# A change to a kernel

A Trainium2 kernel in raw Bass. Each change is traced through the code before it is run; then its result is given, and at the end why.

## The inputs

From the reference program:

~~~python
kernel_name = 'mk_decoder_preln_d1_seqx_r4_f8b758'
~~~

The reference program's inputs, by name, type and shape:

~~~text
x: float32 [16, 128, 256]
ctx_512: float32 [16, 128, 128]
L0_attn_w_qkv: float32 [3072, 256]
L0_attn_w_proj: float32 [256, 1024]
L0_attn_b_proj: float32 [256]
L0_xattn_Wq: float32 [256, 1024]
L0_xattn_Wk: float32 [128, 1024]
L0_xattn_Wv: float32 [128, 1024]
L0_xattn_Wo: float32 [1024, 256]
L0_xattn_bo: float32 [256]
L0_ffn_wi_w: float32 [1024, 256]
L0_ffn_wo_w: float32 [256, 1024]
L0_ffn_lora_As: float32 [8, 16, 256]
L0_ffn_lora_Bs: float32 [8, 1024, 16]
L0_ffn_top_k_indices: int32 [2]
L0_ffn_top_k_values: float32 [2]
~~~

## The kernel

This version passes the check below. Parts that the changes do not touch are left out, as marked.

~~~python
import numpy as np
import concourse.bass as bass
from concourse import mybir
from concourse.alu_op_type import AluOpType as ALU
F32 = mybir.dt.float32
F32R = mybir.dt.float32r
BF16 = mybir.dt.bfloat16
I16 = mybir.dt.int16
I32 = mybir.dt.int32
ACT = mybir.ActivationFunctionType
AX = mybir.AxisListType.X
P = 128
B, NT, D = 16, 128, 256
H, DH = 16, 64
E = H * DH
F = 1024
CTX = 128
RANK = 16
GB = 4
G = B // GB
TOK = GB * NT
KD = D // P
NP = H // 2
NF = F // P
NQ = 4
STEP = 256
QW = E // NQ
FIX = 4096.0
GROW = 1.0 + 2.0 ** -22
LOW = -(8.0 * FIX - 1.0)
EPS = 1e-5
def sbuf_map(nc):
    state = {"at": (nc.sbuf_base + 63) // 64 * 64}
    def place(name, shape, dtype, at=None):
        nbytes = int(np.prod(shape[1:])) * mybir.dt.size(dtype)
        nbytes = (nbytes + 31) // 32 * 32
        if at is None:
            at = state["at"]
            state["at"] = at + nbytes
        return nc.alloc_sbuf_tensor_at(name, list(shape), dtype, offset=at), at, at + nbytes
    return place, state
BLOCKS = 3 * NP
LAG = 3
def build(nc, x, ctxT, wqk, wv, wp, b_proj, wB, bo, wiT, wdT, lora_A, lora_AT, lora_BT, top_i, top_v, out):
    place, mem = sbuf_map(nc)
    def sb(name, shape, dtype, at=None):
        return place(name, shape, dtype, at)[0]
    x_sb = sb("x_sb", [P, B, D], F32)
    region_a = mem["at"]
    wqk_hi = sb("wqk_hi", [P, NP, KD, 2, P], F32R)
    wqk_lo, wqk_at, _ = place("wqk_lo", [P, NP, KD, 2, P], F32R)
# ... lines 52 to 64 left out
    xn = sb("xn", [P, GB, D], F32)
    xnT_hi = sb("xnT_hi", [P, KD, TOK], F32R)
    xnT_lo = sb("xnT_lo", [P, KD, TOK], F32R)
# ... lines 68 to 87 left out
    ident = sb("ident", [P, P], F32)
    ident_b = sb("ident_b", [P, P], BF16)
# ... lines 90 to 129 left out
    banks = [nc.alloc_psum_tensor(f"bank{i}", [P, 512], F32) for i in range(6)]
    pair = nc.alloc_psum_tensor("pair", [P, 1024], F32)
# ... lines 132 to 134 left out
    proj_ps = banks[2:4]
    s_ps = banks[4:6]
# ... lines 137 to 140 left out
    a_ps = (banks[2], banks[6], banks[3])
# ... lines 142 to 145 left out
    def sem(name):
        return nc.alloc_semaphore(name)
# ... lines 148 to 172 left out
    g_const, g_rstd = sem("g_const"), sem("g_rstd")
    idb = sem("idb")
    ln_bn, ln_mv, ln_xn, ln_T, ln_hi, ln_lo = (sem(n) for n in ("ln_bn", "ln_mv", "ln_xn", "ln_T", "ln_hi", "ln_lo"))
# ... lines 176 to 178 left out
    a_blk, a_sgn, a_ri, a_fx = sem("a_blk"), sem("a_sgn"), sem("a_ri"), sem("a_fx")
# ... lines 180 to 184 left out
    def wait(eng, s, value):
        if isinstance(value, int) and value <= 0:
            return
        eng.wait_ge(s, value)
    LOW_ORDER = (("qk", 1), ("qk", 2), ("v", 1), ("qk", 3), ("qk", 4), ("v", 2), ("p", 0), ("qk", 5), ("p", 1),
                 ("qk", 6), ("v", 3), ("p", 2), ("qk", 7), ("p", 3))
    def low_count(kind, i):
        return LOW_ORDER.index((kind, i)) + 1
    def low_part(kind, i):
        if kind == "p":
            return (w[:, 2 * i:2 * i + 2, :].rearrange("p a d -> p (a d)") for w in (wp_raw, wp_hi, wp_lo))
        if kind == "v":
            return (w[:, i, :, :].rearrange("p k c -> p (k c)") for w in (wv_raw, wv_hi, wv_lo))
        return (w[:, i, :, :, :].rearrange("p k a c -> p (k a c)") for w in (wqk_raw, wqk_hi, wqk_lo))
# ... lines 199 to 202 left out
    def opens_b(g, s):
        return isinstance(g, int) and g == 0 and s < LAG
    def merge_chunk(c):
        return slice(c // 2, c // 2 + 1), slice(TOK * (c % 2), TOK * (c % 2) + TOK)
    with nc.Block() as block:
        @block.sync
        def _(sp):
            def load_x(g):
                sp.dma_start(x_sb[:, g * GB:(g + 1) * GB, :],
                             x[g * GB:(g + 1) * GB].rearrange("b p d -> p b d")).then_inc(ld_x[g], 16)
# ... lines 213 to 230 left out
            sp.dma_start(wB_raw[:, :, :], wB).then_inc(ld_wB, 16)
            sp.wait_ge(a_blk, BLOCKS * (G - 1) + 18)
            sp.dma_start(cT_raw[:, :], ctxT[:, 0:TOK]).then_inc(ld_ctx, 16)
            sp.wait_ge(a_blk, BLOCKS * G)
            sp.dma_start(idx_sb[:, :], top_i.rearrange("(a k) -> a k", a=1)).then_inc(ld_idx, 16)
            for g in range(G):
# ... lines 237 to 266 left out
        def _(pool):
            def load_high(kind, i):
                if kind == "v":
                    nc.gpsimd.dma_start(wv_hi[:, i, :, :], wv[:, i, :, :]).then_inc(lh_v[i], 16)
                elif kind == "qk":
                    nc.gpsimd.dma_start(wqk_hi[:, i, :, :, :], wqk[:, i, :, :, :]).then_inc(lh_qk[i], 16)
                elif i == 0:
                    nc.gpsimd.dma_start(wp_hi[:, :, :], wp).then_inc(lh_wp, 16)
            def minus_high(lo, raw, hi, width):
                for c in range(0, width, STEP):
                    last = nc.gpsimd.tensor_tensor(lo[:, c:c + STEP], raw[:, c:c + STEP], hi[:, c:c + STEP].bitcast(F32),
                                                   ALU.subtract)
                return last
            def make_low(kind, i):
                raw_in, hi_in = {"qk": (ld_qk, lh_qk), "v": (ld_v, lh_v), "p": ((ld_wp,) * 4, (lh_wp,) * 4)}[kind]
                pool.wait_ge(raw_in[i], 16)
                if (kind, i) in LOW_ORDER[0:3]:
                    pool.wait_ge(w1_hi, low_count(kind, i))
                else:
                    pool.wait_ge(hi_in[i], 16)
                raw, hi, lo = low_part(kind, i)
                minus_high(lo, raw, hi, 512).then_inc(w_lo, 1)
            nc.gpsimd.memset(s_sgn[:, 0, :], 0.0).then_inc(g_warm, 1)
            nc.gpsimd.memset(ident[:, :], 0.0).then_inc(g_const, 1)
            nc.gpsimd.memset(mhalf[:, :], -0.5).then_inc(g_const, 1)
            nc.gpsimd.memset(growth[:, :], FIX * GROW).then_inc(g_const, 1)
            pool.wait_ge(g_const, 3)
            nc.gpsimd.affine_select(out=ident[:, :], in_=ident[:, :], compare_op=ALU.not_equal, fill=1.0,
                                    base=0, pattern=[[-1, P]], channel_multiplier=1).then_inc(g_const, 1)
            def first_inv_std():
                for j in range(2):
                    at = slice(2 * j, 2 * j + 2)
                    pool.wait_ge((ln_m0, ln_mv)[j], 1)
                    nc.gpsimd.tensor_scalar(veps[:, at], mv[:, at, 1], EPS, (FIX * GROW) ** -2.0, ALU.add,
                                            ALU.mult).then_inc(g_v0, 1)
                    pool.wait_ge(g_v0, j + 1)
                    nc.gpsimd.tensor_tensor(rstd[:, at], veps[:, at], mhalf[:, at], ALU.pow).then_inc(g_r0, 1)
                pool.wait_ge(g_r0, 2)
                nc.gpsimd.sem_inc(g_veps, 1)
                nc.gpsimd.sem_inc(g_rstd, 1)
            def inv_std(n, scaled=False):
                wait(pool, ln_mv, n + 1)
                nc.gpsimd.sem_inc(g_tick, 1)
                unit = (FIX * GROW) ** -2.0 if scaled else 1.0
                nc.gpsimd.tensor_scalar(veps[:, :], mv[:, :, 1], EPS, unit, ALU.add, ALU.mult).then_inc(g_veps, 1)
                wait(pool, g_veps, n + 1)
                nc.gpsimd.tensor_tensor(rstd[:, :], veps[:, :], mhalf[:, :], ALU.pow).then_inc(g_rstd, 1)
            def a_weights(n, half):
                wait(pool, a_rs, n + 1)
                wait(pool, a_p, n - 1)
                nc.gpsimd.tensor_tensor(rsc[:, half, :], rsum[:, half, :], growth[:, :], ALU.mult).then_inc(a_rsc, 1)
                wait(pool, a_T, n - 1)
                wait(pool, a_rsc, n + 1)
                nc.gpsimd.sem_inc(g_tick, 1)
                for t in range(8):
                    i = nc.gpsimd.tensor_scalar(p_int[:, half, t, :], e_sb[:, half, t, :], rsc[:, half, t:t + 1], -0.5,
                                                ALU.mult, ALU.add)
                i.then_inc(a_p, 1)
            def a_limited(g, j):
                wait(pool, a_z, 2 * (g - 1) + j + 1)
                if j == 1:
                    wait(pool, a_zi, 2 * (g - 1) + 1)
                nc.gpsimd.sem_inc(g_tick, 1)
                nc.gpsimd.tensor_scalar(near[:, :], raw_b[:, j * TOK:(j + 1) * TOK], 0.5, -0.5, ALU.min,
                                        ALU.max).then_inc(a_zn, 1)
            def a_add_rows(g, j):
                count = 2 * (g - 1) + j + 1
                wait(pool, a_zi, count)
                nc.gpsimd.sem_inc(g_tick, 1)
                nc.gpsimd.tensor_scalar(raw_b[:, j * TOK:(j + 1) * TOK], zi[:, j, :], LOW, 1.0 / FIX, ALU.max,
                                        ALU.mult).then_inc(a_zf, 1)
                wait(pool, a_zf, count)
                nc.gpsimd.sem_inc(g_tick, 1)
                for b in range(2):
                    xx = x_sb[:, bass.ds((g - 1) * GB + 2 * j + b, 1), :].rearrange("p a d -> p (a d)")
                    i = nc.gpsimd.tensor_tensor(xx, xx, raw_b[:, j * TOK + b * D:j * TOK + (b + 1) * D], ALU.add)
                i.then_inc(a_x, 1)
            def a_slot(g, s, first=False, last=False):
                if first and s == 4:
                    inv_std(g + 1, scaled=True)
                if not first and s == 1:
                    inv_std(g + 1, scaled=not last)
                if not (first and s == 0):
                    a_weights(NP * g + s - 1, (s - 1) % 2)
                if first and s == 5:
                    pool.wait_ge(ld_b, 16)
                    nc.gpsimd.tensor_scalar(bias_a[:, :], bias_a[:, :], FIX, 0.0, ALU.mult, ALU.add).then_inc(g_bias, 1)
                    pool.wait_ge(g_bias, 1)
                if not first and s == 3:
                    a_limited(g, 0)
                if not first and s == 4:
                    a_limited(g, 1)
                if not first and s in (4, 5):
                    a_add_rows(g, s - 4)
                if last and s == 6:
                    pool.wait_ge(ld_ctx, 16)
                    wait(pool, a_fx, BLOCKS * G - 1)
                    nc.gpsimd.tensor_copy(cT_hi[:, :], cT_raw[:, :]).then_inc(b_chi, 1)
                    pool.wait_ge(b_chi, 1)
                    minus_high(cT_lo, cT_raw, cT_hi, TOK).then_inc(b_clo, 1)
                if not first and s in (0, 2):
                    chunk = 2 * (g - 1) + s // 2
                    raw, hi, lo = (w[:, bass.ds(chunk, 1), :].rearrange("p a e -> p (a e)") for w in (wB_raw, wB_hi, wB_lo))
                    minus_high(lo, raw, hi, E).then_inc(wB_done, 1)
# ... lines 371 to 400 left out
            def b_weights(n, half):
                wait(pool, b_rs, n + 1)
                wait(pool, b_T, n - 1)
                nc.gpsimd.sem_inc(g_tick, 1)
                for t in range(8):
                    i = nc.gpsimd.tensor_scalar(p_f[:, half, t, :], e_sb[:, half, t, :], rsum[:, half, t:t + 1], 0.0, ALU.mult, ALU.add)
                i.then_inc(b_p, 1)
            def b_add_bias(g, j):
                if j == 0:
                    wait(pool, ln_xn, G + g + 1)
                    if isinstance(g, int):
                        pool.wait_ge(ld_bb, 16)
                nc.gpsimd.sem_inc(g_tick, 1)
                for b in range(2):
                    xx = x_sb[:, bass.ds(g * GB + 2 * j + b, 1), :].rearrange("p a d -> p (a d)")
                    i = nc.gpsimd.tensor_tensor(xx, xx, bias_b[:, :], ALU.add)
                i.then_inc(b_xb, 1)
            def b_add_rows(g, j):
                wait(pool, b_z, 2 * (g - 1) + j + 1)
                wait(pool, b_xb, 2 * g)
                nc.gpsimd.sem_inc(g_tick, 1)
                for b in range(2):
                    xx = x_sb[:, bass.ds((g - 1) * GB + 2 * j + b, 1), :].rearrange("p a d -> p (a d)")
                    i = nc.gpsimd.tensor_tensor(xx, xx, raw_b[:, j * TOK + b * D:j * TOK + (b + 1) * D], ALU.add)
                i.then_inc(b_x, 1)
            def merged_low(c):
                pool.wait_ge(m_hi, c + 1)
                kt, cols = merge_chunk(c)
                lo, raw, hi = (w[:, kt, cols].rearrange("p a f -> p (a f)") for w in (cw_lo, cw_raw, cw_hi))
                i = minus_high(lo, raw, hi, TOK)
                if c % 2 == 1:
                    i.then_inc(cw_done, 1)
            def b_slot(g, s, first=False, merging=False):
                if s == 4:
                    inv_std(G + g + 1)
# ... lines 436 to 475 left out
            for s in range(NP):
# ... lines 477 to 479 left out
                if s == 6:
# ... lines 481 to 485 left out
                    nc.gpsimd.tensor_tensor(laT[:, :, 96:P], la_raw[:, :, :], laT[:, :, 0:32].bitcast(F32),
                                            ALU.subtract).then_inc(cw_done, 1)
                    pool.wait_ge(ld_la0, 16 * 3)
                    nc.gpsimd.tensor_copy(la0[:, :], la0_raw[:, :]).then_inc(g_la0, 1)
                    pool.wait_ge(g_la0, 2)
                    nc.gpsimd.tensor_tensor(la0[32:64, :], la0_raw[32:64, :], la0[32:64, :].bitcast(F32),
                                            ALU.subtract).then_inc(g_la0, 1)
                    pool.wait_ge(g_la0, 3)
                if s == 3:
# ... lines 495 to 517 left out
        def _(pe):
            def split3(out_, w_pair, m_pair, first, last, **kw):
                (wh, wl), (mh, ml) = w_pair, m_pair
                pe.matmul(out_, wl, mh, start=first, stop=False, **kw)
                pe.matmul(out_, wh, ml, start=False, stop=False, **kw)
                return pe.matmul(out_, wh, mh, start=False, stop=last, **kw)
            pe.wait_ge(g_warm, 1)
            def keep_busy(count):
                for _ in range(count):
                    pe.matmul(o_ps[:, :], s_sgn[:, 0, 0:P], s_sgn[:, 0, :], start=True, stop=True)
            keep_busy(13)
            pe.wait_ge(g_const, 4)
            def normed_T(n, prev_reads):
                wait(pe, ln_xn, n + 1)
                for kt in range(KD):
                    prev_reads(kt)
                    for b in range(GB):
                        last = pe.transpose(proj_ps[kt][:, b * P:(b + 1) * P], xn[:, b, kt * P:(kt + 1) * P],
                                            ident[:, :])
                    last.then_inc(ln_T, 1)
            def a_block_free(g, m):
                s, kind = m // 3, m % 3
                n = NP * g + s
                if kind == 0 and s == 0:
                    wait(pe, ln_lo, 2 * g + 1)
                elif kind < 2 or n < LAG:
                    wait(pe, a_ri, BLOCKS * g + m - 2)
                if kind == 1:
                    wait(pe, a_oi, n - LAG)
                if kind == 2:
                    wait(pe, a_aT, n - LAG + 1)
            def a_block(g, m, weights):
                a_block_free(g, m)
                for kt in range(KD):
                    if m == 0 and kt == 1:
                        wait(pe, ln_lo, 2 * g + 2)
                    last = split3(a_ps[m % 3][:, :], [w[:, kt, :] for w in weights],
                                  [t[:, kt, :] for t in (xnT_hi, xnT_lo)], kt == 0, kt == KD - 1)
                last.then_inc(a_blk, 1)
            def a_rows(g, s):
                m = 3 * s + 2
                a_block_free(g, m)
                for i in range(2):
                    b = 2 * (s % 2) + i
                    for kt in range(KD):
                        last = split3(a_ps[2][:, i * QW:(i + 1) * QW],
                                      [t[:, kt, b * P:(b + 1) * P] for t in (xnT_hi, xnT_lo)],
                                      [w[:, s // 2, kt, :] for w in (wv_hi, wv_lo)], i == 0 and kt == 0, kt == KD - 1,
                                      skip_group_check=True)
                last.then_inc(a_blk, 1)
            def a_transpose(n, half):
                wait(pe, a_p, n + 1)
                wait(pe, a_aT, n)
                for t in range(8):
                    last = pe.transpose(t_ps[:, t * 64:(t + 1) * 64].bitcast(BF16),
                                        p_int[:, half, t, :].bitcast(BF16), ident_b[:, :])
                last.then_inc(a_T, 1)
            def quarters_of(n, p, step, done):
                for b in range(2):
                    for keys in range(2):
                        side = keys ^ step
                        for hh in range(2):
                            h0 = (2 * p + hh) * DH
                            at = slice(keys * DH, (keys + 1) * DH)
                            last = pe.matmul(o_pair[hh * DH:(hh + 1) * DH, side, b * P:(b + 1) * P],
                                             v_sb[at, 2 * side + b, h0:h0 + DH], aT_sb[at, GB * hh + 2 * side + b, :],
                                             start=step == 0 and b == 0, stop=step == 1, skip_group_check=True)
                last.then_inc(done, 1)
            def a_attend(n, p, v_count, step):
                if step == 0:
                    wait(pe, a_aT, n + 1)
                    wait(pe, a_fx, v_count)
                    wait(pe, a_oi, n)
                else:
                    wait(pe, a_half, n + 1)
                quarters_of(n, p, step, (a_half, a_av)[step])
            def a_last_attend(n, p, v_count):
                wait(pe, a_aT, n + 1)
                wait(pe, a_fx, v_count)
                wait(pe, a_oi, n)
                for b in range(GB):
                    for hh in range(2):
                        h0 = (2 * p + hh) * DH
                        last = pe.matmul(o_ps[hh * DH:(hh + 1) * DH, b * P:(b + 1) * P], v_sb[:, b, h0:h0 + DH],
                                         aT_sb[:, GB * hh + b, :], start=True, stop=True)
                last.then_inc(a_av, 1)
            def project_out(n, p, ready, done, weights, y_free, batches=range(GB)):
                wait(pe, ready, n + 1)
                if p == 0:
                    wait(pe, *y_free)
                for b in batches:
                    first = p == 0 and b % 2 == 0
                    last = split3(y_ps[b // 2][:, (b % 2) * D:(b % 2 + 1) * D],
                                  [t[:, b * P:(b + 1) * P] for t in (oT_hi, oT_lo)],
                                  [w[:, p, :] for w in weights], first, p == NP - 1, skip_group_check=True)
                if GB - 1 in batches:
                    last.then_inc(done, 1)
            def score_quarters(s, done):
                for b in range(GB):
                    for rows in range(2):
                        for hh in range(2):
                            at = b * P + rows * DH
                            last = pe.matmul(s_ps[hh][rows * DH:(rows + 1) * DH, b * P:(b + 1) * P],
                                             q_sb[hh * DH:(hh + 1) * DH, s % 2, at:at + DH],
                                             k_sb[hh * DH:(hh + 1) * DH, s % 2, b * P:(b + 1) * P],
                                             start=True, stop=True)
                            if b == GB - 1 and rows == 1:
                                last.then_inc(done, 1)
            def a_scores(n, s, blk):
                wait(pe, a_fx, blk)
                wait(pe, a_si, 2 * n)
                score_quarters(s, a_S)
            def a_slot(g, s, first=False):
                n = NP * g + s
                lagged = not (first and s < LAG)
                if first and s == LAG:
                    pe.wait_ge(idb, 1)
                if lagged:
                    if s == 0:
                        wait(pe, ln_lo, 2 * g + 2)
                    else:
                        wait(pe, a_ri, BLOCKS * g + 3 * s)
                    a_transpose(n - LAG, (s - LAG) % 2)
                def block(t, i):
                    if first and t > 0 and i == 0:
                        wait(pe, w_lo, low_count("qk", t))
                    a_block(g, 3 * t + i, [w[:, t, :, i, :] for w in (wqk_hi, wqk_lo)])
                if not (first and 0 < s <= LAG):
                    block(s, 0)
                block(s, 1)
                if first and s == 0:
                    wait(pe, w0_lo, 2)
                elif first and s % 2 == 0:
                    wait(pe, w_lo, low_count("v", s // 2))
                a_rows(g, s)
                if not (first and s <= LAG):
                    p = (s - LAG - 1) % NP
                    if first:
                        wait(pe, w_lo, low_count("p", p // 2))
                    project_out(n - LAG - 1, p, a_olo, a_pj, (wp_hi, wp_lo), (a_z, 2 * g))
                if s == NP - 1:
                    normed_T(g + 1, lambda kt: wait(pe, a_ri, BLOCKS * (g + 1) - 1 + kt))
                if lagged:
                    p = (s - LAG) % NP
                    gg = g if s >= LAG else g - 1
                    v_count = BLOCKS * gg + 6 * (p // 2) + 6
                    wait(pe, a_ri, BLOCKS * g + 3 * s + 2)
                    a_attend(n - LAG, p, v_count, 0)
                if first and s < LAG:
                    block(s + 1, 0)
                a_scores(n, s, BLOCKS * g + 3 * s + 2)
                if lagged:
                    a_attend(n - LAG, p, v_count, 1)
            for b in range(GB):
                wait(pe, *((ln_xn, 1) if b == GB - 1 else (ln_x0, b + 1)))
                for kt in range(KD):
                    last = pe.transpose(proj_ps[kt][:, b * P:(b + 1) * P], xn[:, b, kt * P:(kt + 1) * P], ident[:, :])
                    if b == GB - 1:
                        last.then_inc(ln_T, 1)
            keep_busy(5)
            pe.wait_ge(w0_lo, 1)
            for s in range(NP):
                a_slot(0, s, first=True)
            for g in range(1, G):
                for s in range(NP):
                    a_slot(g, s)
            pe.wait_ge(wB_done, 6)
            def b_block(g, s, what):
                n = NP * g + s
                if what == "q":
                    out_ = a_ps[0] if opens_b(g, s) else q_ps
                    wait(pe, ln_lo, 2 * (G + g) + 2)
                    if opens_b(g, s):
                        wait(pe, b_q, n)
                    else:
                        wait(pe, b_raw7, n - LAG)
                        if n == LAG:
                            pe.wait_ge(a_oi, NP * G)
                    for kt in range(KD):
                        last = split3(out_[:, :], [w[kt][:, s * P:(s + 1) * P] for w in (wq_hi, wq_lo)],
                                      [t[:, kt, :] for t in (xnT_hi, xnT_lo)], kt == 0, kt == KD - 1)
                elif what == "k":
                    out_ = a_ps[1] if opens_b(g, s) else k_ps
                    if opens_b(g, s):
                        wait(pe, a_oi, NP * G + s - LAG)
                    elif n == LAG:
# ... lines 704 to 721 left out
            def b_transpose(g, s, drain, merging):
# ... lines 723 to 729 left out
                for hh in range(2):
                    if s == 0:
                        wait(pe, ln_lo, 2 * (G + g) + (2 if drain else hh + 1))
                    if hh == 0:
                        wait(pe, b_pT0, n)
# ... lines 735 to 746 left out
            def b_attend_quarters(n, p, v_count, step):
                if step == 0:
                    wait(pe, b_pT, n + 1)
                    wait(pe, b_v, v_count)
                    wait(pe, b_q, n + LAG + 1)
                    wait(pe, b_k, n + LAG + 1)
                else:
                    wait(pe, b_half, n + 1)
                quarters_of(n, p, step, (b_half, b_av)[step])
            def b_scores_quarters(n, s):
                wait(pe, b_q, n + 1)
                wait(pe, b_k, n + 1)
                if n == 0:
                    pe.wait_ge(a_si, 2 * NP * G)
                wait(pe, b_e, n)
                score_quarters(s, b_S)
            def b_attend(n, p, v_count):
                wait(pe, b_pT, n + 1)
                wait(pe, b_v, v_count)
                wait(pe, b_raw, NP * G - LAG)
                wait(pe, b_olo, n)
                for b in range(GB):
                    for hh in range(2):
                        h0 = (2 * p + hh) * DH
                        last = pe.matmul(o_ps[hh * DH:(hh + 1) * DH, b * P:(b + 1) * P], v_sb[:, b, h0:h0 + DH],
                                         aT_sb[:, GB * hh + b, :], start=True, stop=True)
                last.then_inc(b_av, 1)
            def b_merge(c):
                if c == 0:
                    pe.wait_ge(g_la0, 3)
                    pe.wait_ge(g_lb, 4)
                kt, half = c // 2, c % 2
                pe.matmul(pT_ps[1][:, :], la0[:, kt * P:(kt + 1) * P], lb1T[0:96, half * TOK:(half + 1) * TOK],
                          start=True, stop=True).then_inc(m_mm, 1)
            def b_slot(g, s, first=False, drain=False, merging=False):
                n = NP * g + s
                lagged = not (first and s < LAG) and not (drain and s >= LAG)
                def transposes():
                    if opens_b(g, s):
                        if s == 0:
                            wait(pe, ln_lo, 2 * G + 2)
                        wait(pe, b_v, s)
                        a_transpose(NP * G + s - LAG, (s - LAG) % 2)
                    elif lagged:
                        b_transpose(g, s, drain, merging)
                def project(batches=range(GB)):
                    p = (s - LAG - 1) % NP
                    if first and s <= LAG:
                        project_out(NP * G + s - LAG - 1, p, a_olo, a_pj, (wp_hi, wp_lo), None, batches)
                    else:
                        project_out(n - LAG - 1, p, b_olo, b_pj, (wo_hi, wo_lo),
                                    (a_z, 2 * G) if first else (b_z, 2 * g), batches)
                def attend():
                    p = (s - LAG) % NP
                    gg = g if s >= LAG else g - 1
                    b_attend(n - LAG, p, NP * gg + GB * (p // GB) + GB)
# ... lines 803 to 833 left out
                    def free(kt):
                        wait(pe, b_v, n + 1)
                        wait(pe, b_pT, n - LAG + 1)
# ... lines 837 to 850 left out
            def c_low(g, first):
                wait(pe, ln_lo, 2 * (2 * G + g) + 2)
                if first:
                    pe.wait_ge(cw_done, 5)
                    pe.wait_ge(b_v, NP * G)
                for kt in range(KD):
                    pe.matmul(low_ps[:, :], laT[:, kt, :], xnT_hi[:, kt, :], start=kt == 0, stop=False,
                              skip_group_check=True)
                for kt in range(KD):
                    last = pe.matmul(low_ps[0:96, :], laT[:, kt, 0:96], xnT_lo[:, kt, :], start=False,
                                     stop=kt == KD - 1, skip_group_check=True)
                last.then_inc(c_t, 1)
            def c_up(g, s):
                if isinstance(g, int) and g == 0:
                    pe.wait_ge(*(((b_e, NP * G),) * 2 + ((b_pT, NP * G), (b_olo, NP * G)))[s % 4])
                wait(pe, c_r1, NF * g + s - 3)
                for kt in range(KD):
                    last = split3(up_ps[s % 4][:, :], [w[:, kt, s * P:(s + 1) * P] for w in (wi_hi, wi_lo)],
                                  [t[:, kt, :] for t in (xnT_hi, xnT_lo)], kt == 0, kt == KD - 1)
                last.then_inc(c_u, 1)
            def c_low_rank(g, p, n):
                wait(pe, c_g0, n + 1)
                if p == 0:
                    wait(pe, c_tlo, g + 1)
                pe.matmul(up_ps[p % 4][:, :], lb2T[:, p * P:(p + 1) * P], lowT[:, :], start=False, stop=True,
                          skip_group_check=True).then_inc(c_u2, 1)
            for s in range(LAG):
                b_slot(G, s, drain=True)
            def c_slot(g, s, first=False, last=False, drain=False):
                n = NF * g + s
                if not drain and s > (2 if first else 0):
# ... lines 882 to 916 left out
                    c_low_rank(0, 0, 0)
                    c_up(0, 2)
                    b_slot(G, LAG, drain=True)
                elif s == 0 and not drain:
                    c_low(g, False)
                    c_up(g, 0)
            for s in range(NF):
                c_slot(0, s, first=True)
            with pe.Fori(1, G - 1) as g:
                for s in range(NF):
                    c_slot(g, s)
            for s in range(NF):
                c_slot(G - 1, s, last=True)
            for s in range(3):
                c_slot(G, s, drain=True)
        @block.scalar
        def _(act):
            for b in range(2, GB):
                nc.scalar.dma_start(x_sb[:, b, :], x[b]).then_inc(ld_x0[b], 16)
            nc.scalar.dma_start(wv_raw[:, 0, :, :], wv[:, 0, :, :]).then_inc(ld_v[0], 16)
            for kind, raw_in in (("qk", ld_qk[0]), ("v", ld_v[0])):
                act.wait_ge(raw_in, 16)
                raw, hi, _ = low_part(kind, 0)
                nc.scalar.copy(hi, raw).then_inc(w0_hi, 1)
            def xnT_high(n):
                for kt in range(KD):
                    wait(act, ln_T, 2 * n + kt + 1)
                    nc.scalar.copy(xnT_hi[:, kt, :], proj_ps[kt][:, :]).then_inc(ln_hi, 1)
            def sign_of(g, m):
                wait(act, a_blk, BLOCKS * g + m + 1)
                wait(act, a_ri, BLOCKS * g + m - 1)
                nc.scalar.activation(sgn[:, m % 2, :], a_ps[m % 3][:, :], ACT.Sign).then_inc(a_sgn, 1)
            def a_weightsT(n):
                wait(act, a_T, n + 1)
                wait(act, a_av, n)
                nc.scalar.activation(aT_sb[:, :, :].rearrange("p a t -> p (a t)"), t_ps[:, :].bitcast(I16),
                                     ACT.Copy, scale=GROW / FIX).then_inc(a_aT, 1)
            def a_exp(n, half, i):
                if i == 0:
                    wait(act, a_p, n - 1)
                    wait(act, a_rs, n)
                wait(act, a_clip, 2 * n + 1 + i)
                for j in range(4):
                    t = 4 * i + j
                    last = nc.scalar.activation(e_sb[:, half, t, :], si[:, i, j * P:(j + 1) * P], ACT.Exp,
                                                scale=1.0 / FIX, accum_out=sums[:, t:t + 1])
                last.then_inc(a_e, 1)
            def a_out_sign(n):
                wait(act, a_av, n + 1)
                wait(act, a_oi, n)
                if isinstance(n, int) and n == NP * G - 1:
                    nc.scalar.activation(o_sgn[:, :], o_ps[:, :], ACT.Sign).then_inc(a_osgn, 1)
                else:
                    nc.scalar.activation(o_sgn[:, :].rearrange("p (a f) -> p a f", a=2), o_pair, ACT.Sign).then_inc(a_osgn, 1)
            def a_out_high(n):
                wait(act, a_oi, n + 1)
                wait(act, a_pj, n)
                nc.scalar.copy(oT_hi[:, :], oi[:, :]).then_inc(a_ohi, 1)
            def a_slot(g, s, first=False):
                n = NP * g + s
                lagged = not (first and s < LAG)
                if lagged:
                    a_weightsT(n - LAG)
                if not (first and s <= LAG):
                    a_out_high(n - LAG - 1)
                    sign_of(g, 3 * s)
                sign_of(g, 3 * s + 1)
                if first and s <= LAG:
                    sign_of(g, 3 * s + 2)
                if not (first and s == 0):
                    a_exp(n - 1, (s - 1) % 2, 0)
                if not (first and s <= LAG):
                    sign_of(g, 3 * s + 2)
                if first and s == 0:
                    high_part(2)
                if first and 0 < s < LAG:
                    sign_of(g, 3 * s + 3)
                if not (first and s == 0):
                    a_exp(n - 1, (s - 1) % 2, 1)
                if s == NP - 1:
                    xnT_high(g + 1)
                if first and s == 0:
                    sign_of(g, 3 * s + 3)
                for i in range(2):
                    if lagged and i == (0 if first and s == LAG else 1):
                        a_out_sign(n - LAG)
                    wait(act, a_S, 2 * n + i + 1)
                    wait(act, a_si, 2 * n + i - 1)
                    nc.scalar.activation(s_sgn[:, i, :], s_ps[i][:, :], ACT.Sign).then_inc(a_ssgn, 1)
            def high_part(j):
                kind, i = LOW_ORDER[j]
                act.wait_ge({"qk": ld_qk, "v": ld_v}[kind][i], 16)
                raw, hi, _ = low_part(kind, i)
                nc.scalar.copy(hi, raw).then_inc(w1_hi, 1)
            xnT_high(0)
            high_part(0)
            high_part(1)
            sign_of(0, 0)
            for s in range(NP):
                a_slot(0, s, first=True)
            with act.Fori(1, G) as g:
                for s in range(NP):
                    a_slot(g, s)
            def b_y_out(g):
                wait(act, b_pj, NP * g)
                if isinstance(g, int) and g == G:
                    wait(act, b_x, 2 * g - 2)
                else:
                    wait(act, b_xb, 2 * g + 1)
                for j in range(2):
                    nc.scalar.copy(raw_b[:, j * TOK:(j + 1) * TOK], y_ps[j][:, :]).then_inc(b_z, 1)
            def merged_high(c):
                act.wait_ge(m_sum, c + 1)
                kt, half = c // 2, c % 2
                nc.scalar.copy(cw_hi[:, kt, half * TOK:(half + 1) * TOK],
                               cw_raw[:, kt, half * TOK:(half + 1) * TOK]).then_inc(m_hi, 1)
            def b_slot(g, s, first=False, drain=False, merging=False):
                n = NP * g + s
                lagged = not (first and s < LAG) and not (drain and s >= LAG)
# ... lines 1036 to 1078 left out
                if s == NP - 1 and not drain:
                    if g < G - 1:
                        act.wait_ge(ld_ctx, 16 * (g + 2))
                        act.wait_ge(b_blk, BLOCKS * (g + 1))
                        nc.scalar.copy(cT_hi[:, :], cT_raw[:, :]).then_inc(b_chi, 1)
                    xnT_high(G + g + 1)
                if lagged:
# ... lines 1086 to 1088 left out
                    if drain:
                        wait(act, b_pj, n - LAG)
                        nc.scalar.copy(oT_hi[:, :], o_ps[:, :]).then_inc(b_ohi, 1)
                    else:
                        wait(act, b_olo, n - LAG)
                        for side in (1, 0):
                            at = slice(side * 2 * P, (side + 1) * 2 * P)
                            nc.scalar.copy(o_raw[:, at], o_pair[:, side, :]).then_inc((b_raw, b_raw7)[side], 1)
                        wait(act, b_pj, n - LAG)
                        wait(act, b_raw7, n - LAG + 1)
                        wait(act, b_raw, n - LAG + 1)
                        nc.scalar.copy(oT_hi[:, :], o_raw[:, :]).then_inc(b_ohi, 1)
            for s in range(NP):
                b_slot(0, s, first=True)
# ... lines 1103 to 1107 left out
            def c_low_high(g):
                wait(act, c_t, g + 1)
                nc.scalar.copy(lowT[:, :], low_ps[:, :]).then_inc(c_thi, 1)
            for s in range(LAG):
                b_slot(G, s, drain=True)
                if s == 0:
                    c_low_high(0)
            def c_slot(g, s, first=False, last=False, drain=False):
                n = NF * g + s
                if s == NF - 1 and not last:
# ... lines 1118 to 1130 left out
                if not (first and s < 1) and not (drain and s >= 1):
# ... lines 1132 to 1134 left out
                    if drain or (last and s == NF - 1):
                        for h in range(2):
                            at = slice(2 * h * P, 2 * h * P + 2 * P)
                            wait(act, *((c_gh, 2 if drain else 1), (c_g, n))[h])
                            nc.scalar.copy(tile_hi[p % 2][:, at], hid[:, p % 2, at]).then_inc((c_hh, c_ghi)[h], 1)
                    else:
                        wait(act, c_g, n)
                        nc.scalar.copy(tile_hi[p % 2][:, :], hid[:, p % 2, :]).then_inc(c_ghi, 1)
                if first and s == 1:
                    b_y_out(G)
# ... lines 1145 to 1156 left out
        def _(dve):
            V = nc.vector
            def norm_stats(n, g, batches=range(GB)):
                for b in batches:
                    i = V.bn_stats(bn_st[:, b, :], x_sb[:, bass.ds(g * GB + b, 1), :].rearrange("p a d -> p (a d)"))
                if GB - 1 in batches:
                    i.then_inc(ln_bn, 1)
                elif isinstance(n, int) and n == 0 and 1 in batches:
                    i.then_inc(ln_b0, 1)
            def add_last_rows(b):
                wait(dve, c_y, b + 1)
                xx = x_sb[:, (G - 1) * GB + b, :]
                V.tensor_tensor(xx, xx, last_ps[b][:, 0:D], ALU.add).then_inc(c_xb, 1)
            def add_rows(gp, j, z, done):
                xx = x_sb[:, bass.ds(gp * GB + 2 * j, 2), :].rearrange("p a d -> p (a d)")
                V.tensor_tensor(xx, xx, z, ALU.add).then_inc(done, 1)
            def norm_moments(batches=range(GB)):
                for b in batches:
                    i = V.bn_aggr(mv[:, b, :], bn_st[:, b, :])
                i.then_inc(ln_mv if GB - 1 in batches else ln_m0, 1)
# ... lines 1177 to 1199 left out
            raw, hi, lo = low_part("qk", 0)
            V.tensor_tensor(lo, raw, hi.bitcast(F32), ALU.subtract).then_inc(w0_lo, 1)
            norm_apply(0, 0, (ln_T, 0), (2, 3))
            def xnT_low(n):
                for kt in range(KD):
                    wait(dve, ln_hi, 2 * n + kt + 1)
                    V.tensor_tensor(xnT_lo[:, kt, :], proj_ps[kt][:, :], xnT_hi[:, kt, :].bitcast(F32),
                                    ALU.subtract).then_inc(ln_lo, 1)
            def to_int(g, m):
                wait(dve, a_sgn, BLOCKS * g + m + 1)
                wait(dve, a_fx, BLOCKS * g + m - 1)
                V.scalar_tensor_tensor(ri[:, m % 2, :], sgn[:, m % 2, :], -0.5, a_ps[m % 3][:, :],
                                       ALU.mult, ALU.add).then_inc(a_ri, 1)
            def clipped(g, m, dst, src, scale):
                wait(dve, a_ri, BLOCKS * g + m + 1)
                V.tensor_scalar(dst, src, LOW, scale, ALU.max, ALU.mult).then_inc(a_fx, 1)
            def q_rows(g, s):
                clipped(g, 3 * s, q_sb[:, s % 2, :], ri[:, (3 * s) % 2, :], GROW / (FIX * DH ** 0.5))
            def k_rows(g, s):
                clipped(g, 3 * s + 1, k_sb[:, s % 2, :], ri[:, (3 * s + 1) % 2, :], 1.0)
            def early_q(g, s, n):
                wait(dve, a_S, 2 * n - 2)
                to_int(g, 3 * s)
                q_rows(g, s)
            def limited(n):
                for i in range(2):
                    wait(dve, a_si, 2 * n + i + 1)
                    V.tensor_scalar(si[:, i, :], si[:, i, :], LOW, None, ALU.max).then_inc(a_clip, 1)
            def qk(g, s, n, made):
                if not made:
                    wait(dve, a_S, 2 * n - 2)
                    to_int(g, 3 * s)
                to_int(g, 3 * s + 1)
                if made and s > 0:
                    limited(n - 1)
                if not made:
                    q_rows(g, s)
                k_rows(g, s)
            def v_free(g, s):
                return NP * (g - 1) + 2 * (s // 2) + 2
            def v_rows(s):
                return v_sb[:, 2 * (s % 2):2 * (s % 2) + 2, QW * (s // 2):QW * (s // 2) + QW]
            def a_out(n):
                wait(dve, a_osgn, n + 1)
                wait(dve, a_olo, n)
                if isinstance(n, int) and n == NP * G - 1:
                    V.scalar_tensor_tensor(oi[:, :], o_sgn[:, :], -0.5, o_ps[:, :], ALU.mult, ALU.add).then_inc(a_oi, 1)
                else:
                    ints, signs = (t[:, :].rearrange("p (a f) -> p a f", a=2) for t in (oi, o_sgn))
                    V.scalar_tensor_tensor(ints, signs, -0.5, o_pair, ALU.mult, ALU.add).then_inc(a_oi, 1)
            def a_out_low(n):
                wait(dve, a_pj, n)
                wait(dve, a_ohi, n + 1)
                V.tensor_tensor(oT_lo[:, :], oi[:, :], oT_hi[:, :].bitcast(F32), ALU.subtract).then_inc(a_olo, 1)
            def a_recip(n, half):
                wait(dve, a_e, 2 * n + 2)
                wait(dve, a_rsc, n - 1)
                V.reciprocal(rsum[:, half, :], sums[:, :]).then_inc(a_rs, 1)
            def y_out(g, halves=range(2)):
                wait(dve, a_pj, NP * g)
                wait(dve, a_x, 2 * g)
                bias = bias_a[:, :].rearrange("p (a d) -> p a d", a=1).broadcast_to([P, 2, D])
                for j in halves:
                    V.tensor_tensor(raw_b[:, j * TOK:(j + 1) * TOK].rearrange("p (a d) -> p a d", a=2),
                                    y_ps[j][:, :].rearrange("p (a d) -> p a d", a=2), bias, ALU.add).then_inc(a_z, 1)
            def round_y(g, j):
                count = 2 * (g - 1) + j + 1
                wait(dve, a_zn, count)
                V.scalar_tensor_tensor(zi[:, j, :], raw_b[:, j * TOK:(j + 1) * TOK], GROW, near[:, :], ALU.mult,
                                       ALU.subtract).then_inc(a_zi, 1)
            def between_groups(g, s, first):
                stats_at, apply_at = (2, 5) if first else (0, 2)
                if s in (stats_at, stats_at + 1):
                    norm_stats(g + 1, (g + 1) % G, (0, 1) if s == stats_at else (2, 3))
                if s in (apply_at, 6):
                    norm_apply(g + 1, (g + 1) % G, (ln_T, 2 * g + 2), (0, 1) if s == apply_at else (2, 3))
                if not first and s in (4, 5):
                    round_y(g, s - 4)
            def a_slot(g, s, first=False):
                n = NP * g + s
                lagged = not (first and s < LAG)
                qk(g, s, n, first and s <= LAG)
                if first and s == 2:
                    dve.wait_ge(ld_x[1], 16)
                if first and s == NP - 1:
                    dve.wait_ge(g_bias, 1)
                    for loaded in ld_x[2:]:
                        dve.wait_ge(loaded, 16)
                between_groups(g, s, first)
                stats_done = s == (3 if first else 1)
                if stats_done:
                    wait(dve, ln_bn, g + 2)
                to_int(g, 3 * s + 2)
                if stats_done:
                    norm_moments()
                if not first:
                    wait(dve, a_av, v_free(g, s))
                clipped(g, 3 * s + 2, v_rows(s), ri[:, s % 2, :].rearrange("p (a c) -> p a c", a=2), 1.0)
                if not (first and s == 0):
                    a_recip(n - 1, (s - 1) % 2)
                if not first and s == LAG:
                    y_out(g, (0,))
                if s == NP - 1:
                    xnT_low(g + 1)
                if first and s < LAG:
                    early_q(g, s + 1, n + 1)
                for i in range(2):
                    if lagged and i == (0 if first and s == LAG else 1):
                        a_out(n - LAG)
                    wait(dve, a_ssgn, 2 * n + i + 1)
                    V.scalar_tensor_tensor(si[:, i, :], s_sgn[:, i, :], -0.5, s_ps[i][:, :], ALU.mult,
                                           ALU.add).then_inc(a_si, 1)
                if not (first and s < LAG):
                    limited(n)
                if lagged:
                    a_out_low(n - LAG)
                if not first and s == LAG:
                    y_out(g, (1,))
            xnT_low(0)
            dve.wait_ge(w0_hi, 2)
            raw, hi, lo = low_part("v", 0)
            V.tensor_tensor(lo, raw, hi.bitcast(F32), ALU.subtract).then_inc(w0_lo, 1)
            dve.wait_ge(g_const, 4)
            V.tensor_copy(ident_b[:, :], ident[:, :]).then_inc(idb, 1)
            early_q(0, 0, 0)
            for s in range(NP):
                a_slot(0, s, first=True)
            with dve.Fori(1, G) as g:
                for s in range(NP):
                    a_slot(g, s)
            def c_expert0(g, s, n):
                wait(dve, c_u, n + 1)
                wait(dve, c_g, n - 1)
                V.tensor_scalar(hid0[:, s % 2, :], up_ps[s % 4][:, :], 0.0, top_sb[:, 0:1], ALU.max,
                                ALU.mult).then_inc(c_g0, 1)
            def b_v_rows(g, s):
                wait(dve, b_blk, BLOCKS * g + 3 * s + 3)
                V.tensor_copy(v_sb[:, s % GB, TOK * (s // GB):TOK * (s // GB) + TOK],
                              (a_ps[2] if opens_b(g, s) else v_ps)[:, :]).then_inc(b_v, 1)
            def merged_sum(c):
                if c == 0:
                    dve.wait_ge(ld_wi, 16)
                dve.wait_ge(m_mm, c + 1)
                kt, cols = merge_chunk(c)
                w = cw_raw[:, kt, cols].rearrange("p a f -> p (a f)")
                V.tensor_tensor(w, w, pT_ps[1][:, :], ALU.add).then_inc(m_sum, 1)
            def b_k_rows(g, s):
                n = NP * g + s
                if isinstance(n, int) and n < 2:
                    wait(dve, a_S, 2 * (NP * G + s) - 2)
                wait(dve, b_S, 2 * n - 2)
                wait(dve, b_blk, BLOCKS * g + 3 * s + 2)
                V.tensor_copy(k_sb[:, s % 2, :], (a_ps[1] if opens_b(g, s) else k_ps)[:, :]).then_inc(b_k, 1)
            def low_rows(n, attended):
                wait(dve, b_ohi, n + 1)
                V.tensor_tensor(oT_lo[:, :], attended[:, :], oT_hi[:, :].bitcast(F32), ALU.subtract).then_inc(b_olo, 1)
            def b_slot(g, s, first=False, drain=False, merging=False):
                n = NP * g + s
                lagged = not (first and s < LAG) and not (drain and s >= LAG)
# ... lines 1359 to 1384 left out
                def values():
                    if first:
                        wait(dve, a_av, NP * (G - 1) + GB * (s // GB) + GB)
                    else:
                        wait(dve, b_av, NP * (g - 1) + GB * (s // GB) + GB)
                    b_v_rows(g, s)
# ... lines 1391 to 1424 left out
                if s == NP - 1 and not drain and g < G - 1:
                    dve.wait_ge(b_chi, g + 2)
                    V.tensor_tensor(cT_lo[:, :], cT_raw[:, :], cT_hi[:, :].bitcast(F32), ALU.subtract).then_inc(b_clo, 1)
                if s == NP - 1:
                    xnT_low(G + g + 1)
# ... lines 1430 to 1439 left out
            def c_low_low(g):
                wait(dve, c_thi, g + 1)
                V.tensor_tensor(lowT[32:64, :], low_ps[32:64, :], lowT[32:64, :].bitcast(F32),
                                ALU.subtract).then_inc(c_tlo, 1)
            for s in range(LAG):
                b_slot(G, s, drain=True)
                if s == 1:
                    c_low_low(0)
            def c_slot(g, s, first=False, last=False, drain=False):
                n = NF * g + s
                if not drain:
# ... lines 1451 to 1456 left out
                if not (first and s < 2) and not (drain and s >= 2):
                    p = (s - 2) % NF
                    if drain:
                        for h in range(2):
                            at = slice(2 * h * P, 2 * h * P + 2 * P)
                            wait(dve, *((c_hh, s + 1), (c_ghi, n - 1))[h])
                            V.tensor_tensor(tile_lo[p % 2][:, at], hid[:, p % 2, at], tile_hi[p % 2][:, at].bitcast(F32),
                                            ALU.subtract).then_inc((c_lh, c_glo)[h], 1)
                    else:
                        wait(dve, c_ghi, n - 1)
                        V.tensor_tensor(tile_lo[p % 2][:, :], hid[:, p % 2, :], tile_hi[p % 2][:, :].bitcast(F32),
                                        ALU.subtract).then_inc(c_glo, 1)
                if s == NF - 1 and not last:
                    xnT_low(2 * G + g + 1)
# ... lines 1471 to 1508 left out
INPUTS = ["x", "ctx_512", "L0_attn_w_qkv", "L0_attn_w_proj", "L0_attn_b_proj", "L0_xattn_Wq", "L0_xattn_Wk",
          "L0_xattn_Wv", "L0_xattn_Wo", "L0_xattn_bo", "L0_ffn_wi_w", "L0_ffn_wo_w", "L0_ffn_lora_As",
          "L0_ffn_lora_Bs", "L0_ffn_top_k_indices", "L0_ffn_top_k_values"]
def kernel(**inputs):
# ... lines 1513 to 1537 left out
    for name, a in laid_out.items():
        a = np.ascontiguousarray(a)
        arrays[f"in_{name}"] = a
        args.append(nc.dram_tensor(f"in_{name}", a.shape, mybir.dt.from_np(a.dtype), kind="ExternalInput").ap())
    out = nc.dram_tensor("out", (B, NT, D), F32, kind="ExternalOutput").ap()
# ... lines 1543 to 1546 left out
~~~

## The check

Each version is built for the chip and then run in the instruction-level simulator with its race detector on. The run must end, and the outputs must be finite and agree with the reference within bounds. A version can fail by a data race, a semaphore race, a deadlock, NaN or inf, wrong values, a read of memory that it has not written, or a refusal by the build. The simulator fills memory that was never written with NaN and refuses most reads of bytes that still belong to an earlier tile.

## Change 1, to the kernel above

~~~diff
--- before.py
+++ after.py
@@ -293,6 +293,8 @@
             pool.wait_ge(g_const, 3)
             nc.gpsimd.affine_select(out=ident[:, :], in_=ident[:, :], compare_op=ALU.not_equal, fill=1.0,
                                     base=0, pattern=[[-1, P]], channel_multiplier=1).then_inc(g_const, 1)
+            pool.wait_ge(g_const, 4)
+            nc.gpsimd.tensor_copy(ident_b[:, :], ident[:, :]).then_inc(idb, 1)
             def first_inv_std():
                 for j in range(2):
                     at = slice(2 * j, 2 * j + 2)
@@ -642,7 +644,7 @@
                     if first and t > 0 and i == 0:
                         wait(pe, w_lo, low_count("qk", t))
                     a_block(g, 3 * t + i, [w[:, t, :, i, :] for w in (wqk_hi, wqk_lo)])
-                if not (first and 0 < s <= LAG):
+                if not (first and s <= LAG):
                     block(s, 0)
                 block(s, 1)
                 if first and s == 0:
@@ -671,11 +673,21 @@
             for b in range(GB):
                 wait(pe, *((ln_xn, 1) if b == GB - 1 else (ln_x0, b + 1)))
                 for kt in range(KD):
-                    last = pe.transpose(proj_ps[kt][:, b * P:(b + 1) * P], xn[:, b, kt * P:(kt + 1) * P], ident[:, :])
-                    if b == GB - 1:
-                        last.then_inc(ln_T, 1)
-            keep_busy(5)
+                    to = (2 * kt + b % 2) * P
+                    last = pe.transpose(proj_ps[b // 2][:, to:to + P], xn[:, b, kt * P:(kt + 1) * P], ident[:, :])
+                if b % 2 == 1:
+                    last.then_inc(ln_T, 1)
+            keep_busy(2)
             pe.wait_ge(w0_lo, 1)
+            pe.wait_ge(ln_hi, 2)
+            q0_hi, q0_lo = ([w[:, 0, kt, 0, :] for kt in range(KD)] for w in (wqk_hi, wqk_lo))
+            for kt in range(KD):
+                pe.matmul(a_ps[0][:, :], q0_lo[kt], xnT_hi[:, kt, :], start=kt == 0, stop=False)
+                pe.matmul(a_ps[0][:, :], q0_hi[kt], xnT_hi[:, kt, :], start=False, stop=False)
+            pe.wait_ge(ln_lo, 2)
+            for kt in range(KD):
+                last = pe.matmul(a_ps[0][:, :], q0_hi[kt], xnT_lo[:, kt, :], start=False, stop=kt == KD - 1)
+            last.then_inc(a_blk, 1)
             for s in range(NP):
                 a_slot(0, s, first=True)
             for g in range(1, G):
@@ -938,6 +950,11 @@
                 act.wait_ge(raw_in, 16)
                 raw, hi, _ = low_part(kind, 0)
                 nc.scalar.copy(hi, raw).then_inc(w0_hi, 1)
+            def first_xnT_high():
+                for j in range(2):
+                    act.wait_ge(ln_T, j + 1)
+                    nc.scalar.copy(xnT_hi[:, :, j * 2 * P:(j + 1) * 2 * P],
+                                   proj_ps[j][:, :].rearrange("p (k c) -> p k c", k=KD)).then_inc(ln_hi, 1)
             def xnT_high(n):
                 for kt in range(KD):
                     wait(act, ln_T, 2 * n + kt + 1)
@@ -1008,7 +1025,7 @@
                 act.wait_ge({"qk": ld_qk, "v": ld_v}[kind][i], 16)
                 raw, hi, _ = low_part(kind, i)
                 nc.scalar.copy(hi, raw).then_inc(w1_hi, 1)
-            xnT_high(0)
+            first_xnT_high()
             high_part(0)
             high_part(1)
             sign_of(0, 0)
@@ -1315,12 +1332,14 @@
                     a_out_low(n - LAG)
                 if not first and s == LAG:
                     y_out(g, (1,))
-            xnT_low(0)
+            for j in range(2):
+                dve.wait_ge(ln_hi, j + 1)
+                at = slice(j * 2 * P, (j + 1) * 2 * P)
+                V.tensor_tensor(xnT_lo[:, :, at], proj_ps[j][:, :].rearrange("p (k c) -> p k c", k=KD),
+                                xnT_hi[:, :, at].bitcast(F32), ALU.subtract).then_inc(ln_lo, 1)
             dve.wait_ge(w0_hi, 2)
             raw, hi, lo = low_part("v", 0)
             V.tensor_tensor(lo, raw, hi.bitcast(F32), ALU.subtract).then_inc(w0_lo, 1)
-            dve.wait_ge(g_const, 4)
-            V.tensor_copy(ident_b[:, :], ident[:, :]).then_inc(idb, 1)
             early_q(0, 0, 0)
             for s in range(NP):
                 a_slot(0, s, first=True)
~~~

### Trace

1. The diff, in order.
 - Pool: adds `pool.wait_ge(g_const, 4)` and a `tensor_copy` of `ident` (F32) to `ident_b` (BF16), with `idb` +1.
 - PE `a_slot`: `block(s, 0)` is now skipped for `first and s == 0` too. This touches `a_ps[0]`, `a_blk`.
 - PE prologue: the transposes are regrouped by batch pair into `proj_ps[b // 2]`. `ln_T` is raised after b=1 and b=3, and `keep_busy` goes from 5 to 2. Six explicit matmuls into `a_ps[0]` wait on `w0_lo`, `ln_hi` and `ln_lo`, and raise `a_blk`.
 - ACT: adds `first_xnT_high`, which reads `proj_ps[j]`, writes `xnT_hi[:, :, 256j:256j+256]` and raises `ln_hi`. Its call replaces `xnT_high(0)`.
 - DVE: `xnT_low(0)` is replaced by a two-trip loop over `proj_ps[j]`, `xnT_lo` and `ln_lo`. The `ident_b` copy and its `g_const` wait are gone.

2. Pool copy. The producer is `affine_select(...).then_inc(g_const, 1)`, the fourth increment after three memsets, so the wait for 4 covers it and also orders the Q7 cores. Both operands are in SBUF at [128, 128], so the engine never touches PSUM. Are `ident_b` and `idb` still ready for the reader? `pe.wait_ge(idb, 1)` stands at `first and s == LAG`, before the first `a_transpose`. `idb` gets one increment, now from Pool and no longer from DVE. The removed DVE wait guarded only the read of `ident` in the printed code. `norm_apply` is partly left out, and it ran before the removed wait for n=0 in any case. This closes at `pe.wait_ge(idb, 1)`.

3. Count of `a_blk`. Before, slot 0 gave block(0,0) → 1, block(0,1) → 2, `a_rows` → 3 and block(1,0) → 4. After, the explicit chain gives 1, then 2, 3 and 4 as before. Slots 1 to 3 skip `block(s, 0)` as before, because the previous slot issues it for s < LAG. Slot 4 issues its own. `sign_of(0, 0)` waits for `a_blk` ≥ 1 and meets it. No count moves.

4. Transposes. For b=0, kt=0: bank `proj_ps[0]`, columns 0:128. For b=0, kt=1: `to` = 256, columns 256:384. For b=1: columns 128:256 and 384:512. For b=2 and 3 the same columns of `proj_ps[1]`. ACT reads `proj_ps[0]` as (k=2, c=256): k=0 holds batches 0 and 1 of kt 0, and k=1 the same batches of kt 1. The destination `xnT_hi[:, :, 0:256]` is tokens of batches 0 and 1. For j=1 it is tokens 256:512. The layout matches what `a_rows` reads at `b * P`. `ln_T` reaches 1 after b=1 and 2 after b=3, matching `j + 1`. The later `xnT_high(1)` waits for 3 and 4, and `normed_T` raises those. ACT reads bank `proj_ps[0]` while PE writes `proj_ps[1]`, which are different banks. Values and counts are right here.

5. DVE's `xnT_low` replacement. Trip j=0 waits for `ln_hi` ≥ 1 and reads `proj_ps[0]`. Trip j=1 waits for `ln_hi` ≥ 2 and reads `proj_ps[1]`. Each raises `ln_lo` by 1, ending at 2. It has one PSUM input and one SBUF input, with equal shapes [128, 2, 256], so it is legal. The high part is read after ACT wrote it. During j=0 on DVE, ACT may be running j=1 in another bank.

6. Arithmetic of the explicit chain. The first matmul, lo(kt0)·xnT_hi(kt0), has `start=True`. The next three and the two `xnT_lo` products accumulate, and the last has `stop=True`. These are the same six products that `split3` would issue for two kt values. `xnT_hi` is whole at `ln_hi` ≥ 2 and `xnT_lo` at `ln_lo` ≥ 2. Weights: `w0_lo` ≥ 1 comes from the DVE subtraction that reads the high part. Its own wait sits in left-out lines and is unchanged by the diff. Six terms are present and none is doubled.

7. What memory does that chain write? `proj_ps = banks[2:4]` and `a_ps = (banks[2], banks[6], banks[3])`, so `a_ps[0]` and `proj_ps[0]` are the same PSUM tensor, `banks[2]`. Two engines read it after the transposes: ACT in `first_xnT_high` j=0, and DVE in the subtraction j=0. Is the first matmul, with `start=True` over all 512 columns, ordered after both?
 - ACT read: its end raises `ln_hi` to 1, and PE waits for 2. Ordered.
 - DVE read: its end raises `ln_lo` to 1. PE's waits before the first matmul are `pe.wait_ge(w0_lo, 1)` and `pe.wait_ge(ln_hi, 2)`. `pe.wait_ge(ln_lo, 2)` comes only after four matmuls.

8. Could another wait carry the DVE order? `w0_lo` reaches 1 with the `qk` low part, which DVE issues before `norm_apply(0, 0, (ln_T, 0), (2, 3))` and before the new loop, so it says nothing of the loop. `ln_hi` = 2 is raised by ACT after its j=1 copy, which waits only for `ln_T` ≥ 2. ACT waits for nothing that DVE does after the normalisation. `ln_xn`, already met, also predates the DVE read. The second `w0_lo` increment comes after the loop but is awaited only in slot 0. So DVE's `tensor_tensor` of `proj_ps[0]` and PE's write of `a_ps[0]` have no edge between them.

9. The removed path did have the edge. `a_block_free(0, 0)` has `kind == 0 and s == 0`, which gives `wait(pe, ln_lo, 1)`. Under the old split by kt that meant bank 2 had been read. `block(0, 0)` was its only user in slot 0, and skipping it drops that wait. The explicit code does not put it before the first write.

10. How it shows. DVE's j=0 subtraction starts at `ln_hi` = 1. PE starts at `ln_hi` = 2, one ACT copy later, so timing may often let DVE finish first, but nothing enforces it. The Trainium skill's PSUM page says that a TensorE write and a VectorE read of one bank and quadrant at once is a collision that the hardware does not arbitrate, and that such access must be guarded by semaphores. If the write did win, `xnT_lo` would take query sums in place of transposed rows. The race detector judges by order, so the missing edge is enough.

11. Remaining places. `block(0, 1)` writes `banks[6]`, which the transposes do not use, and follows `ln_lo` ≥ 2. `a_rows(0, 0)` writes `banks[3]`, read by DVE j=1 before `ln_lo` = 2, so it is ordered. Deadlock: PE waits on ACT and DVE, which wait on `ln_T` ≤ 2, already issued by PE. DVE's `early_q` waits for `a_sgn`, raised after `a_blk` 1, and what the chain needs of DVE, `w0_lo` 1 and `ln_lo` 2, is issued earlier on DVE. No cycle.

12. Weighing. Counts, layout, legality and the moved `ident_b` copy hold. The one fault is PE's overwrite of `banks[2]` with only `ln_hi` awaited while DVE may still read it as `proj_ps[0]`. The missing edge exists on every schedule, while wrong values would need an unlucky one. The forecast is a data race on that PSUM bank.

Verdict before the run: it fails with a data race (chance of passing: 4 in 100).

### Result

The version failed with a data race.

~~~text
PsumBankConflict: PSUM bank conflict (core 0): PE WRITE(bank2) and the earlier DVE READ(bank2) both use PSUM bank 2, partitions 0-31, and nothing orders them: the earlier instruction is DVE instruction #14 and engine PE is only synchronized with DVE instructions through #13.
Prior Instruction I-9696 : DVE TensorTensor wait:S[ln_hi]>=1 out=[dt.float32r@xnT_lo_65_set:[[1024, 128], [512, 2], [1, 256]]] in=[dt.float32@bank2_set:[[512, 128], [1, 512]], dt.float32@xnT_hi_64_set:[[1024, 128], [512, 2], [1, 256]]] op=AluOpType.subtract  update:S[ln_lo]++1
Current Instruction I-1462 :  PE Matmult wait:S[ln_hi]>=2 out=[dt.float32@bank2_set:[[512, 128], [1, 512]]] in=[dt.float32r@xnT_hi_64_set:[[1024, 128], [1, 512]], dt.float32r@wqk_lo_51_set:[[4096, 128], [1, 128]]] start_tensor_calc=True stop_tensor_calc=False tile_size=(128, 128) tile_position=(0, 0) 
~~~

## Trying a fix

Steps 7 to 9 found this fault: I-9696 is the j=0 subtraction reading `proj_ps[0]`, and I-1462 is the first explicit matmul into `a_ps[0]`, both on bank2. The repair must restore `ln_lo` ≥ 1 before that write; the later wait for 2 still guards `xnT_lo`.

~~~diff
--- before.py
+++ after.py
@@ -681,4 +681,5 @@
             pe.wait_ge(w0_lo, 1)
             pe.wait_ge(ln_hi, 2)
+            pe.wait_ge(ln_lo, 1)
             q0_hi, q0_lo = ([w[:, 0, kt, 0, :] for kt in range(KD)] for w in (wqk_hi, wqk_lo))
             for kt in range(KD):
~~~

The first `ln_lo` increment is attached to the DVE read of bank 2, so PE can no longer overwrite it early. DVE reaches that increment with `ln_hi` ≥ 1, which needs only transposes already issued, so no cycle arises. The second increment follows the first on DVE, and no count moves. The remaining risk is a second fault that the first hid, perhaps around the moved `ident_b` copy or in left-out lines. A pass is expected. Chance of passing: 91 in 100.

The patched version passed the check.

The pass confirms that the missing `ln_lo` ≥ 1 was the fault; the patched version was not run on a chip. The patch cures it and keeps the change. It gives up the overlap of the first four matmuls with DVE's j=0 subtraction, while j=1 may still overlap them. "The repair must restore `ln_lo` ≥ 1" is too strong: transposing into banks that the early matmuls do not write could also separate the accesses.

## Why change 1 failed

The deciding rule is the check's bank conflict rule: accesses of two engines to one PSUM bank on the same partitions (the message names 0-31) need an order. The Trainium skill's PSUM page agrees: a TensorE write and a VectorE read of one bank and quadrant at once raise `PSUM_COLLISION`, and the colliding read mostly gets wrong data. Before the change, `a_block_free` supplied the order. A chip has no ordering here either, so harm is possible whenever the two overlap; not run.

The trace in hindsight. The forecast before the first run was right. Step 7 decided it by resolving both names to `banks[2]` and finding `ln_lo` awaited too late; step 8 ruled out `w0_lo`, and step 9 named the lost wait. Recounted: `a_blk` reaches 4 in slot 0 both ways, the chain has six matmuls, and `ln_T` stands at 2 after the prologue's transposes. Steps 2, 6 and 8 touched left-out lines around `norm_apply` and the first `w0_lo` increment; the printed subtraction raising `w0_lo` stands before `norm_apply(0, 0, (ln_T, 0), (2, 3))`, so step 8 holds. The patched version keeps the moved `ident_b` copy, the regrouped transposes and the six-matmul chain, and its pass settles those doubts for the simulator.

To carry over. When a change hoists a matmul ahead of a wait or skips the helper that held the wait, resolve its output to the physical PSUM bank and check that every earlier reader on each engine, not only the last in the chain, is ordered before the first write, by a direct wait or through a chain of waits.
